# A change to a kernel

A Trainium2 kernel in raw Bass. Each change is traced through the code before it is run; then its result is given, and at the end why.

## The inputs

The reference program's inputs, by name, type and shape:

~~~text
x: float32 [3125, 256]
src: int32 [53125]
dst: int32 [53125]
edge_type_200: int32 [53125]
edge_weight: float32 [53125]
L0_gnn_Ws: float32 [4, 256, 64]
L0_gnn_bs: float32 [4, 64]
L0_gnn_aw: float32 [4, 129]
L0_gnn_ab: float32 [4]
L0_ffn_gate_w: float32 [256, 16]
L0_ffn_gate_b: float32 [16]
L0_ffn_w1: float32 [16, 256, 512]
L0_ffn_w2: float32 [16, 256, 512]
L0_ffn_w3: float32 [16, 512, 256]
L1_gnn_rel_emb: float32 [200, 256]
L1_gnn_weight_neighbor: float32 [256, 256]
L1_gnn_a: float32 [768, 1]
L1_gnn_W3: float32 [768, 768]
L1_gnn_loop_weight: float32 [256, 256]
L1_gnn_evolve_loop_weight: float32 [256, 256]
L1_ffn_attention_mask: float32 [8, 1, 1, 256]
L1_ffn_wr: float32 [256, 1]
L1_ffn_br: float32 [1]
L1_ffn_w1: float32 [256, 1024]
L1_ffn_b1: float32 [1024]
L1_ffn_w2: float32 [1024, 256]
L1_ffn_b2: float32 [256]
~~~

## The kernel

This version passes the check below. Parts that the changes do not touch are left out, as marked.

~~~python
from contextlib import ExitStack
import numpy as np
import concourse.bass as bass
from concourse import mybir
F32 = mybir.dt.float32
F32R = mybir.dt.float32r
BF16 = mybir.dt.bfloat16
I32 = mybir.dt.int32
U16 = mybir.dt.uint16
U8 = mybir.dt.uint8
ALU = mybir.AluOpType
ACT = mybir.ActivationFunctionType
AXX = mybir.AxisListType.X
N = 3125
E = 53125
D = 256
NT = 25
# ... lines 18 to 20 left out
ET = 440
EP = 128 * EC + 128
NG = ET // 4
NG0 = 107
DUMP = N + 128
PADID = 60000.0
NX = 16
MT = 64
# ... lines 29 to 35 stand in the diff
KK = 1561
WEX = 3072
GW = 458
UT = 13
FH = 1024
ROWB = 5 * 128
FTW = 2 * 264
def constants():
# ... lines 44 to 48 left out
    c = {
        "ident": np.eye(128),
        "lowtri": (p[None, :] <= p[:, None]),
        "strict": (p[:, None] < p[None, :]),
        "ones": np.ones((128, 128)),
# ... lines 54 to 65 left out
        "sixteenths": np.broadcast_to(16.0 ** -f[:4], (128, 4)),
        "outside": np.where(np.arange(25)[None, :] * 128 + p[:, None] < N, 0.0, -1e30),
        "due": np.broadcast_to([sum(d <= g for d in DUE) for g in range(NG0)], (128, NG0)),
    }
    at, off = {}, 0
    for k, v in c.items():
        at[k] = (off, v.shape[1])
        off += v.shape[1]
    return np.concatenate([v.astype(np.float32) for v in c.values()], axis=1), at
CONST, CONST_AT = constants()
SP, POOL = "sp", "pool"
# ... lines 77 to 92 left out
        after = [a for a in after if a is not None]
# ... lines 94 to 100 left out
        return self(self.eng.dma_start, out, in_, after=after, sem=sem, inc=16, **kw)
    def own(self, fn, *after):
        self.items.append((fn, (), {}, [a for a in after if a is not None], None, 0))
    def last(self):
        return (self.sem, self.sem.n)
    def emit(self, items=None, seen=None):
        seen = {} if seen is None else seen
        for op, args, kw, after, sem, inc in self.items if items is None else items:
# ... lines 109 to 124 left out
def build(nc, A, out, upto=99):
    ctx = ExitStack()
    with ctx:
        nsem = [0]
        def sb(name, shape, dt=F32, cx=ctx):
            nsem[0] += 1
            return cx.enter_context(nc.sbuf_tensor(f"{name}_{nsem[0]}", shape, dt))
        def ps(name, shape, cx, dt=F32):
            nsem[0] += 1
            return cx.enter_context(nc.psum_tensor(f"{name}_{nsem[0]}", shape, dt))
# ... lines 135 to 137 left out
        free = {SP: [], POOL: []}
        def sems(n, cx, kind=SP):
            got = [free[kind].pop() if free[kind] else sem() for _ in range(n)]
# ... lines 141 to 145 left out
        vec, act, pe, pool, sp = nc.vector, nc.scalar, nc.tensor, nc.gpsimd, nc.sync
        V, S, T, P, Y = (Queue(e, sem(k)) for e, k in ((vec, "v"), (act, "s"), (pe, "t"), (pool, "p"), (sp, "y")))
        everyone = (V, S, T, P, Y)
        def act_copy(out_, in_, *after, **kw):
            return S(act.activation, out_, in_, ACT.Copy, after=after, **kw)
        def barrier():
            return [q.last() for q in everyone]
        flags = {}
        def load_flags(names, ready):
            for q in everyone:
                def run(q=q):
                    for n in names:
                        if (id(q), n) not in flags:
                            flags[id(q), n] = q.eng.alloc_register(f"more{n}")
                        q.eng.reg_load(flags[id(q), n], more[0:1, n:n + 1])
                q.own(run, *ready)
        def conditional(n, body):
# ... lines 163 to 167 left out
            kept = [(q.items, q.sem) for q in everyone]
# ... lines 169 to 171 left out
            done = barrier() + [(new, new.n) for new, _ in own.values()]
# ... lines 173 to 182 left out
        def C(name, rows=128, cols=None):
            o, w = CONST_AT[name]
            return cst[0:rows, o:o + (cols or w)]
        ident = C("ident")
        iota = C("iota")
        xs = sb("xs", [128, NT, D])
# ... lines 189 to 191 left out
        more = sb("more", [1, 5], I32)
# ... lines 193 to 225 left out
        def sort_records(ph, vflag, rec_out, rec, b0, first, PSC, pre):
# ... lines 227 to 229 left out
            off = sb("off", [128, 2], F32, ph)
            xv, xt, xs_ = sem(), sem(), sem()
            flag = vflag[1]
# ... lines 233 to 266 left out
            def tensor():
                for j in range(26):
                    pe.wait_ge(xv.h, at_total[j])
                    pe.matmul(PSC, C("strict"), off[:, 0:1], start=True, stop=True).then_inc(xt.h, 1)
# ... lines 271 to 278 left out
        def prologue(front):
            FT, AS, eterm, smd = front["FT"], front["AS"], front["eterm"], front["smd"]
            ph = ExitStack()
            with ph:
# ... lines 283 to 301 left out
                xn = sb("xn", [128, 3, D], F32, ph)
# ... lines 303 to 305 left out
                PT = ps("pt", [128, 2, 512], ph)
# ... lines 307 to 359 left out
                st = {}
# ... lines 361 to 363 left out
                def t_transpose(j):
                    for k in range(2):
                        bi_["tr", j] = T(pe.transpose, PT[:, j % 2, 128 * k:128 * k + 128], xn[:, j % 3, 128 * k:128 * k + 128],
                                         ident, after=[bi_["n", j], cst_in, bi_.get(("ev", j - 2))])
# ... lines 368 to 398 left out
                for i in range(12):
                    j = 1 + i
                    junk[i] = V(vec.tensor_scalar, jk[:, i % 3, :], f0[:], float(128 * j), None, ALU.is_lt, ALU.add,
                                accum_out=cnt[:, j:j + 1], after=[junk.get(i - 3), b_t])
# ... lines 403 to 405 left out
                    ct_[i] = S(act.activation, jk[:, 3 + i % 3, :], f0[:], ACT.Sign, bias=C("below")[:, j:j + 1],
                               accum_out=cnt[:, j:j + 1], after=[f_t, cst_in, ct_.get(i - 3)])
                t = V(vec.scalar_tensor_tensor, jk[:, 0, :], b0[:, 0:EC], 0.0, b0[:, 1:EC + 1], ALU.add, ALU.is_gt,
                      accum_out=cnt[:, 25:26], after=[junk[9], b_t])
# ... lines 410 to 424 left out
                V(vec.tensor_copy, oner[:], C("ones", 2))
# ... lines 426 to 487 left out
                gs = sems(4, ph, POOL)
                gat = []
                for g in range(4):
                    n = 128 if g < 3 else ET - 384
                    gat.append(P(pool.indirect_dma_start, R[0:n, g].rearrange("p s a -> p (s a)"), None, rec_d,
                                 bass.IndirectOffsetOnAxis(ap=qi[0:n, g:g + 1], axis=0), after=[qt, rec_out, z6], sem=gs[g], inc=16))
# ... lines 494 to 548 left out
                return barrier() + [jr_in, rows_out]
        def gnn0_loop(front, bar):
            FT, AS, eterm, smd = front["FT"], front["AS"], front["eterm"], front["smd"]
            ph = ExitStack()
            with ph:
# ... lines 554 to 564 left out
                PT = ps("pt", [128, 2, 512], ph)
# ... lines 566 to 570 left out
                ready = front["ready"] + bar
# ... lines 572 to 597 left out
                def feats(t):
# ... lines 599 to 606 left out
                    for c in range(2):
                        def mm(c=c):
# ... lines 609 to 621 left out
                def weight(p):
# ... lines 623 to 626 left out
                    k["w", p] = S(act.activation, FW[:, p % 4, :, 256:260], sc[:, p % 2, 1].rearrange("p (i h) -> p i h", i=2), ACT.Exp,
                                  scale=-0.05, after=[k["rl", p], k.get(("cb", 2 * p - 7))])
                def scale(p):
                    b = 2 * p % 4
                    k["sc", p] = V(vec.tensor_tensor, FW[:, p % 4, :, 0:256].rearrange("p i (h c) -> p i h c", h=4),
                                   PF[:, b:b + 2, 0:256].rearrange("p i (h c) -> p i h c", h=4),
                                   FW[:, p % 4, :, 256:260].unsqueeze(3).to_broadcast([128, 2, 4, 64]), ALU.mult, after=[k["w", p], k["c", p]])
# ... lines 634 to 658 left out
                def groups(a, b):
                    end[0] = b
                    for g in range(a, a + NB - 1):
                        load(g)
                    high(a)
                    high2(a)
                    onehot(a)
                    scores(a)
                    product(a)
                    sources(2 * a)
                    onehot(a + 1)
                    high(a + 1)
                    ahead(2 * a)
                    high2(a + 1)
                    for p in range(2 * a, 2 * b + 2):
                        g = p // 2
                        if p % 2 == 0:
                            sources(p + 1)
                            ahead(p + 1)
                        if p > 2 * a + 1:
                            for t in (2 * p - 4, 2 * p - 3):
                                combine(t)
                                scatter(t)
                        if p % 2 == 0:
                            scores(g + 1)
                            load(g + NB - 1)
                            product(g + 1)
                            if g < b:
                                index(g)
                                onehot(g + 2)
                                index2(g)
                        else:
                            sources(p + 1)
                            high(g + 2)
                            ahead(p + 1)
                            high2(g + 2)
                    return [k["out", t] for t in range(4 * b - 8, 4 * b)]
# ... lines 696 to 698 left out
                return barrier() + done
        def x1_stage(mo, g1, bar):
            ph = ExitStack()
            with ph:
# ... lines 703 to 712 left out
                gs = sem()
# ... lines 714 to 716 left out
                k, st = {}, {}
# ... lines 718 to 765 left out
                xn = sb("xn", [128, NT, D], F32, ph)
# ... lines 767 to 775 left out
                with fx:
# ... lines 777 to 784 left out
                    PT = ps("pt", [128, 4, 512], fx)
# ... lines 786 to 809 left out
                    def norm(j):
                        k["n", j] = normalize(xn[:, j], j, st, *bar)
                    def store(j):
                        k["st", j] = Y.dma(tn_d[128 * j:128 * j + 128, :], xn[:, j], ts[j % 4], k["n", j])
                    def transpose(j):
                        for c in range(2):
                            k["tr", j] = T(pe.transpose, PT[:, j % 4, 128 * c:128 * c + 128], xn[:, j, 128 * c:128 * c + 128], ident,
                                           after=[k["n", j], k.get(("lg", j - 4))])
                    def evac(j):
                        k["ev", j] = act_copy(xT[:, j % 3].rearrange("p k t -> p (k t)"), PT[:, j % 4, 0:256], k["tr", j], k.get(("mm", j - 3)))
# ... lines 820 to 837 left out
                    def at(f, j):
                        if 0 <= j < NT:
                            f(j)
# ... lines 841 to 889 left out
                PR = ps("pr", [128, 2, 512], ph)
                V(vec.tensor_scalar, w1[:, 7], C("valid"), -9000.0, 9000.0, ALU.mult, ALU.add, after=bar)
                WX, RP, s3b = g1["WX"], g1["RP"], g1["s3b"]
                done = [k["x", NT - 1], k["ev", NT - 1], k["b", NT - 1], k["mm", NT - 1], k["wa", 5]]
# ... lines 894 to 975 left out
                la = sb("la", [128, BY_OTHERS, 128], BF16, ph)
# ... lines 977 to 1045 left out
                V(vec.tensor_copy, t1[:, 2], PS[:, 0:MT], after=[sl["last"]])
# ... lines 1047 to 1054 left out
                return barrier() + tn_out
        def expert_weights(mo, *ready):
            WR, row, k, regs, wsm = mo["WR"], mo["row"], mo["k"], {}, [[sem() for _ in range(3)] for _ in range(3)]
            def weights(u, end):
                if u >= end:
                    return
                def rows():
# ... lines 1062 to 1068 left out
                for c, name in enumerate(("L0_ffn_w1", "L0_ffn_w2", "L0_ffn_w3")):
# ... lines 1070 to 1073 left out
                    free = ((("sa", u - 3, 0), ("sd", u - 3, 0)), (("sa", u - 3), ("sp", u - 3, 0)), (("sd", u - 3), ("sp", u - 3)))[c]
                    k["w", u, c] = Y(dma, sem=wsm[u % 3][c], inc=16, after=[k.get(f) for f in free])
# ... lines 1076 to 1083 left out
        def experts(mo, g1, bar):
            ph = ExitStack()
            with ph:
# ... lines 1087 to 1094 left out
                PH = ps("ph", [128, 2, 2, 512], ph)
# ... lines 1096 to 1103 left out
                def if_first(q, u, name, count, body):
# ... lines 1105 to 1108 left out
                    def run():
# ... lines 1110 to 1113 left out
                        with eng.If_ne(r[2], 0):
                            o = eng.snap(r[0], min_val=0, max_val=2 * WEX)
                            w = eng.snap(r[1], min_val=0, max_val=4 * WEX)
                            def raw(c):
# ... lines 1118 to 1126 left out
                            body(raw, hi, lo, wait)
# ... lines 1128 to 1134 left out
                def split_a(u):
                    free = k.get(("h2", u - 3))
                    def body(raw, hi, lo, wait):
                        wait(free, k["w", u, 0])
                        act.activation(hi(0), raw(0), ACT.Copy).then_inc(k["sa", u][0].h, 1)
                        wait(k["w", u, 1])
                        act.activation(hi(1), raw(1), ACT.Copy).then_inc(k["sa", u][0].h, 1)
                    if_first(S, u, "sa", ssa, body)
                def split_d(u):
                    free = k.get(("om", u - 3))
                    def body(raw, hi, lo, wait):
                        wait(k["sa", u, 0])
                        vec.tensor_tensor(lo(0), raw(0), hi(0).bitcast(F32), ALU.subtract).then_inc(k["sd", u][0].h, 1)
                        wait(free, k["w", u, 2])
                        vec.tensor_copy(hi(2), raw(2)).then_inc(k["sd", u][0].h, 1)
                    if_first(V, u, "sd", ssd, body)
                def split_p(u):
                    def body(raw, hi, lo, wait):
                        wait(k["sa", u])
                        pool.tensor_tensor(lo(1), raw(1), hi(1).bitcast(F32), ALU.subtract).then_inc(k["sp", u][0].h, 1)
                        wait(k["sd", u])
                        pool.tensor_tensor(lo(2), raw(2), hi(2).bitcast(F32), ALU.subtract).then_inc(k["sp", u][0].h, 1)
# ... lines 1157 to 1218 left out
                    last = sb("last", [1, ET], I32, ph)
# ... lines 1220 to 1274 left out
                done = tiles(0, MT0, lambda s: s)
                load_flags([1], bar)
                conditional(1, rest)
                return barrier() + done
        def x2_stage(mo, g1, bar):
            ph = ExitStack()
            with ph:
                YB = sb("YB", [128, 4, 2, D], F32, ph)
                xn = sb("xn", [128, 3, D], F32, ph)
                TB = sb("TB", [128, 4, 258], F32, ph)
                s2f = sb("s2f", [128, 3, NT], F32, ph)
                PT = ps("pt", [128, 2, 512], ph)
                PF = ps("pf", [128, 3, 512], ph)
                ys, ts = sems(4, ph), sems(4, ph)
                prob, HT, s2p = mo["prob"], g1["HT"], g1["s2p"]
                k, st = {}, {}
# ... lines 1291 to 1299 left out
                def norm(j):
                    k["n", j] = normalize(xn[:, j % 3], j, st, k.get(("tr", j - 3)))
                def transpose(j):
                    for c in range(2):
                        k["tr", j] = T(pe.transpose, PT[:, j % 2, 128 * c:128 * c + 128], xn[:, j % 3, 128 * c:128 * c + 128], ident,
                                       after=[k["n", j], k.get(("ev", j - 2)), *bar])
                def evac(j):
                    k["ev", j] = act_copy(HT[:, :, 128 * j:128 * j + 128], PT[:, j % 2, 0:256].rearrange("p (k t) -> p k t", k=2), k["tr", j])
                def product(j):
                    for c in range(2):
                        k["mm", j] = T(pe.matmul, PF[:, j % 3, 0:258], HT[:, c, 128 * j:128 * j + 128], g1["WX"][:, c, :], start=c == 0,
                                       stop=c == 1, after=[k["ev", j], k.get(("tb", j - 3))])
                def table(j):
                    k["tb", j] = act_copy(TB[:, j % 4], PF[:, j % 3, 0:258], k["mm", j], k.get(("st", j - 4)), k.get(("s2", j - 4)))
                def store(j):
                    k["st", j] = Y.dma(tab_d[128 * j:128 * j + 128, :], TB[:, j % 4, 0:257], ts[j % 4], k["tb", j])
                    k["s2", j] = V(vec.tensor_copy, s2f[:, 0, j:j + 1], TB[:, j % 4, 257:258], after=[k["tb", j]])
                for f in pipeline(NT, load, lambda j: None, lambda j: add(j, 0), lambda j: add(j, 1), lambda j: norm_stats(j, [k["x", j]], st),
                                  lambda j: norm_aggr(j, st), lambda j: norm_scale(j, st), *[lambda j: None] * 2, norm, transpose,
                                  evac, product, table, store):
# ... lines 1320 to 1326 left out
                return barrier() + [k["st", j] for j in range(NT - 4, NT)]
        def gnn1_loop(g1, ff, bar):
            ph = ExitStack()
            with ph:
# ... lines 1331 to 1333 left out
                RR = sb("RR", [128, NR, GW], F32, ph)
                TD = sb("TD", [128, 2, 200], F32, ph)
                OF = sb("OF", [128, 8, 128], F32, ph)
                LW = sb("LW", [128, 2, 2, D], F32, ph)
                zr = sb("zr", [128, GW], F32, ph)
                sc = sb("sc", [128, 2, 6, 4], F32, ph)
                gix = sb("gix", [128, ET], I32, ph)
                PA = ps("pa", [128, 4, 512], ph)
                P2 = ps("p2", [128, 2, 512], ph)
                PL = ps("pl", [128, 2, 512], ph)
                AGG, HT, s2p, s3e = (g1[n] for n in ("AGG", "HT", "s2p", "s3e"))
                jr = jrows[:].rearrange("o k t -> o (k t)").rearrange("o (g a i) -> o g a i", a=4, i=4)
                ls = sem()
                Y.dma(LW[:, :, 0], A["L1_gnn_loop_weight"].rearrange("(k p) c -> p k c", p=128), ls, *bar)
                lw_in = Y.dma(LW[:, :, 1], A["L1_gnn_evolve_loop_weight"].rearrange("(k p) c -> p k c", p=128), ls, *bar)
                pre = V(vec.tensor_tensor, gix[:], mcol[:, 1, :], maskc[:], ALU.mult, after=bar)
                z = V(vec.memset, zr[:], 0.0, after=bar)
                za = V(vec.memset, PA[:], 0.0, after=bar)
                one = V(vec.memset, RR[:, :, GW - 1:GW], 1.0, after=bar)
# ... lines 1353 to 1359 stand in the diff
                    if g < end[0]:
                        k["bc", g] = Y.dma(BC[:, g % NB], rows_d[4 * g:4 * g + 4, 0:128].partition_broadcast(128), bs[g % NB], *bar,
                                           k.get(("oh", g - NB)))
                def gather(t):
                    if t < 4 * end[0]:
                        k["ga", t] = P(pool.indirect_dma_start, RR[:, t % NR, 0:257], None, tab_d, bass.IndirectOffsetOnAxis(ap=gix[:, t:t + 1], axis=0),
                                       after=[*bar, pre, k.get(("acc", t - NR))], sem=gs[t % NR], inc=16)
# ... lines 1367 to 1370 left out
                def dst_scores(g):
# ... lines 1372 to 1380 left out
                    for i in range(4):
                        def mm(i=i):
                            return pe.matmul(P2[:, g % 2, 3 * i:3 * i + 3], OD[:, g % 3, i, :], s2f[:, bass.ds(regs["j"][i], 3)],
                                             start=i == 0, stop=i == 3, skip_group_check=True)
                        k["s2", g] = T(mm, after=[k["oh", g], k.get(("sr", g - 2))])
                def alpha(g):
# ... lines 1387 to 1389 left out
                    def start():
                        k["sr", g] = V(vec.tensor_reduce, q[:, 0], P2[:, g % 2, 0:12].rearrange("p (i c) -> p i c", c=3), AXX, ALU.add,
                                       after=[k["s2", g], k.get(("of", 4 * g - 5))])
                        k["sg", g] = V(vec.tensor_tensor, q[:, 1], RR[:, w:w + 4, 256], s3e[:, 4 * g:4 * g + 4], ALU.add,
                                       after=[k["ga", 4 * g + i] for i in range(4)] + [g1["s3"][4 * g + 3]])
                    def total():
                        k["sg", g] = V(vec.tensor_tensor, q[:, 2], q[:, 0], q[:, 1], ALU.add, after=[k["sg", g], k["sr", g]])
                    def leaky():
                        k["sg", g] = V(vec.scalar_tensor_tensor, q[:, 3], q[:, 2], 0.01, q[:, 2], ALU.mult, ALU.max, after=[k["sg", g]])
                        k["ex", g] = S(act.activation, q[:, 4], q[:, 3], ACT.Exp, after=[k["sg", g]])
                    def inverse():
                        k["sg", g] = V(vec.reciprocal, q[:, 5], q[:, 4], after=[k["ex", g]])
                    def ratio():
                        k["al", g] = V(vec.tensor_tensor, q[:, 0], q[:, 4], q[:, 5], ALU.mult, after=[k["sg", g], k["sr", g]])
                    return [start, total, leaky, inverse, ratio]
# ... lines 1405 to 1419 left out
                def accumulate(t):
# ... lines 1421 to 1427 left out
                    def mm():
# ... lines 1429 to 1437 left out
                def close(p):
                    sev, v0 = sv[0], sv[0].n
                    free = [k["acc", 2 * p], k["acc", 2 * p + 1]], list(x3["read"])
                    def run():
                        for i in range(2):
                            t = (2 * p + i) % 4
                            with act.If_ne(regs["e"][8 + t], 0):
                                for x, n in [free[0][i], *free[1]]:
                                    act.wait_ge(x.h, n)
                                b = PA[:].rearrange("p b c -> p (b c)")[:, bass.ds(act.snap(regs["e"][t], min_val=0, max_val=3 * 512), GW)]
                                a = AGG[:].rearrange("p j c -> p (j c)")[:, bass.ds(act.snap(regs["e"][4 + t], min_val=0, max_val=(NT - 1) * GW), GW)]
# ... lines 1449 to 1455 left out
                    S.own(run, z)
                    k["cl", p] = sev.up(4)
                    x3["closed"] = [(sev, v0 + 3)]
                def groups(a, b):
# ... lines 1460 to 1474 left out
                    for g in range(a, b):
                        if g == NG0 - 2:
                            load_flags([0, 3], bar)
                        load(g + NB - 1)
                        start, total, leaky, inverse, ratio = alpha(g + 1)
# ... lines 1480 to 1482 left out
                        total()
                        types(4 * g + 10)
                        leaky()
                        if g > a:
                            close(2 * g - 1)
                        relation_scores(g1, 2, bar)
                        inverse()
# ... lines 1490 to 1520 stand in the diff
            XO = sb("XO", [128, XR, D], F32, cx)
# ... lines 1522 to 1527 stand in the diff
            AGG, RP, HT = g1["AGG"], g1["RP"], g1["HT"]
# ... lines 1529 to 1563 stand in the diff
                k["ag", j] = V(vec.bn_aggr, mv[:, j, :], bst[:, j, :], after=[k["bs", j]])
            def root(a, b):
                t = V(vec.tensor_scalar, rstd[:, a:b], mv[:, a:b, 1], 1e-5, None, ALU.add, after=[k["ag", b - 1]])
                k["sq", a] = S(act.activation, rstd[:, a:b], rstd[:, a:b], ACT.Sqrt, after=[t])
            def scale(a, b):
                t = V(vec.reciprocal, rstd[:, a:b], rstd[:, a:b], after=[k["sq", a]])
                V(vec.scalar_tensor_tensor, nmr[:, a:b], mv[:, a:b, 0], -1.0, rstd[:, a:b], ALU.mult, ALU.mult, after=[t])
                t = V(vec.tensor_scalar, rp1[:, a:b], rstd[:, a:b], 1.0, None, ALU.add)
                for j in range(a, b):
                    k["ln", j] = t
            def norm(j):
                k["n", j] = S(act.activation, xn[:, j % XB, 0:D], XO[:, j % XR], ACT.Identity, bias=nmr[:, j:j + 1], scale=rstd[:, j:j + 1],
                              after=[k["ln", j], k.get(("st", j - XB)), k.get(("w", j - XB))])
            def shifted(j):
                k["x", j] = S(act.activation, xn[:, j % XB, D + 1:], XO[:, j % XR], ACT.Identity, bias=nmr[:, j:j + 1], scale=rp1[:, j:j + 1],
                              after=[k.get(("st", j - XB))])
            def weigh(j):
# ... lines 1581 to 1586 stand in the diff
                r = 128 if j < NT - 1 else NL
                Y.dma(tw_d[128 * j:128 * j + 128, :], xn[:, j % XB, 0:D + 1], ts[j % XB], k["n", j], k["b", j])
                k["st", j] = Y.dma(out["out"][128 * j:128 * j + r, :], xn[0:r, j % XB, D + 1:], ts[j % XB], k["x", j])
# ... lines 1590 to 1620 stand in the diff
                at(V, g + 1, scale, a, b)
                for j in range(a, b if b < 22 else a):
# ... lines 1623 to 1638 stand in the diff
                    kept = dict(k)
                    k.clear()
                    for q in everyone:
                        q.own(lambda: None, *before)
                    for a in range(0, EARLY, 5):
                        b = min(a + 5, EARLY)
                        for j in range(a, b):
                            transpose(j)
                            evac(j)
                            relations(j)
                            loops(j, 0)
                            loops(j, 1)
                            for f in (degree, relu, loop_a, loop_b, stats, aggr):
                                f(j)
                        root(a, b)
                        scale(a, b)
# ... lines 1655 to 1722 stand in the diff
            with ph:
                wt, gidx, gs, TH, ST = (ff[n] for n in ("wt", "gidx", "gs", "TH", "ST"))
                fraw = sb("fraw", [128, 4096], F32, ph)
                fh, fl = ff["fh"], ff["fl"]
                raw_in = []
                for c, v in enumerate((A["L1_ffn_w1"].rearrange("(k p) f -> p k f", p=128), A["L1_ffn_w2"].rearrange("(k p) f -> p k f", p=128))):
                    raw_in.append(Y.dma(fraw[:, 2048 * c:2048 * c + 2048].rearrange("p (k f) -> p k f", k=2 + 6 * c), v, sem(), *bar))
                s_ = sem()
                for c in range(8):
                    Y.dma(ff["b1"][:, c:c + 1], A["L1_ffn_b1"][128 * c:128 * c + 128].rearrange("(p o) -> p o", o=1), s_, *bar)
                b_in = Y.dma(ff["b2"][:], A["L1_ffn_b2"].partition_broadcast(128), s_, *bar)
                def split(c, q):
# ... lines 1735 to 1742 stand in the diff
                jk = sb("jk", [128, 16], F32, ph)
                x_ = sb("x_", [128, 1], F32, ph)
                rc = sb("rc", [128, 1], F32, ph)
                mask = sb("mask", [128, NT], F32, ph)
                onb = sb("onb", [128, 128], BF16, ph)
                ib = sb("ib", [128, 128], BF16, ph)
# ... lines 1749 to 1753 left out
                EO = sb("EO", [128, NT, UT], BF16, ph)
                EF = sb("EF", [128, NT, 2, UT], BF16, ph)
                L = sb("L", [128, NT, 128], BF16, ph)
                LA = sb("LA", [128, 2, 128], F32, ph)
                PQ = ps("pq", [128, 3, 512], ph)
                zt = P(pool.memset, cu[:], 0.0, after=bar)
# ... lines 1760 to 1765 stand in the diff
                    if total is not None:
                        t = T(pe.matmul, PQ[:, 1, 1:2], C("ones"), rc[:], start=True, stop=True)
                    V(vec.tensor_copy, cu[:, 0, 16:], mask[:], after=z)
                    c = 0
                    for i in (1, 2, 4, 8, 16):
                        V(vec.tensor_tensor, cu[:, 1 - c, 16:], cu[:, c, 16:], cu[:, c, 16 - i:16 - i + NT], ALU.add)
                        c = 1 - c
                    V(vec.scalar_tensor_tensor, pi[:, 0], cu[:, c, 16:], PQ[:, 1, 0:1], pen[:], ALU.add, ALU.add, after=[t])
                    if total is not None:
                        k["bad"] = V(vec.tensor_scalar, total, PQ[0:1, 1, 1:2], float(KK), None, ALU.not_equal)
# ... lines 1776 to 1783 left out
                    for j in range(NT):
                        if j % 5 == 4:
                            t = S(act.activation, LA[:, j // 5 % 2], ib[:], ACT.Abs, bias=pf[:, 2, j:j + 1], scale=-1.0, after=[lo, k.get(("la", j - 10))])
                            k["l", j] = k["la", j] = S(act.activation, L[:, j], LA[:, j // 5 % 2], ACT.Relu, bias=1.0, scale=-1.0, after=[t])
# ... lines 1788 to 1798 left out
                V(vec.scalar_tensor_tensor, d[:, 0], wt[:], gs[:, 3:4], C("outside"), ALU.subtract, ALU.add, after=[ready, *bar])
                c = 0
                for r in range(4):
                    V(vec.tensor_tensor, ge[:, 0:15], d[:, c].unsqueeze(1).to_broadcast([128, 15, NT]),
                      TH[:, r].unsqueeze(2).to_broadcast([128, 15, NT]), ALU.is_ge)
                    v = V(vec.tensor_reduce, cb[:, 0:15], ge[:, 0:15], AXX, ALU.add)
                    t = T(pe.matmul, PQ[:, 0, 0:15], onb[:], cb[:, 0:15], start=True, stop=True, after=[v, zt])
                    V(vec.scalar_tensor_tensor, jk[:, 0:15], PQ[:, 0, 0:15], float(KK), ST[:, r:r + 1].to_broadcast([128, 15]), ALU.is_ge, ALU.mult,
                      accum_out=x_[:], after=[t])
                    V(vec.tensor_scalar, d[:, 1 - c], d[:, c], x_[:], None, ALU.subtract)
                    c = 1 - c
                k["rc"] = V(vec.tensor_scalar, mask[:], d[:, c], 0.0, None, ALU.is_ge, ALU.add, accum_out=rc[:])
                k["g"] = places(more[0:1, 4:5], [zt])
                load_flags([4], [k["bad"]])
                split(2, V)
                split(3, V)
                before = barrier()
                def longer(swap):
# ... lines 1817 to 1825 left out
                    kept = dict(k)
# ... lines 1827 to 1865 left out
                return [*bar, *stored, k["g"]], barrier() + [b_in]
        def ffn(ff, tokens):
            chosen, bar = tokens
            ph = ExitStack()
            with ph:
# ... lines 1871 to 1878 left out
                PH = ps("ph", [128, 3, 512], ph)
                PO = ps("po", [128, 2, 512], ph)
                gs, ss = sems(UT, ph, POOL), sems(4, ph, POOL)
                kept = [128 if u < UT - 1 else KK - 128 * (UT - 1) for u in range(UT)]
                rows = [n + n % 2 for n in kept]
                k = {}
                TERMS = ((0, 0), (0, 1), (1, 0))
                for u in range(UT):
                    r = rows[u]
                    k["g", u] = P(pool.indirect_dma_start, XG[0:r, u, :], None, tw_d, bass.IndirectOffsetOnAxis(ap=gidx[0:r, u:u + 1], axis=0),
                                  after=chosen, sem=gs[u], inc=16)
# ... lines 1890 to 1914 left out
                def down(u):
# ... lines 1916 to 1923 left out
                    k["oo", u] = act_copy(OO[0:r, u % 4], O1[0:r, u % 2], k["o1", u], k.get(("so", u - 4)), scale=XG[0:r, u, D:D + 1])
                    k["so", u] = P(pool.indirect_dma_start, out["out"], bass.IndirectOffsetOnAxis(ap=gidx[0:kept[u], u:u + 1], axis=0),
                                   OO[0:kept[u], u % 4], None, compute_op=ALU.add, after=[k["oo", u]], sem=ss[u % 4], inc=16)
# ... lines 1927 to 1950 left out
        g1 = {"WX": sb("WX", [128, 2, 258]), "RP": sb("RP", [128, 2, D]), "s3b": sb("s3b", [128, 200]), "s3e": sb("s3e", [128, ET]),
# ... lines 1952 to 1956 left out
        if upto >= 2:
            bar = x1_stage(mo, g1, bar)
        if upto >= 3:
            bar = experts(mo, g1, bar)
        wx.close()
        ff = {"cx": ExitStack(), "wt": sb("wt", [128, NT]), "br": sb("br", [128, 1]), "gidx": sb("fgidx", [128, UT], I32),
              "gs": sb("gs", [128, 4]), "wa": sb("wa", [128, 20]), "TH": sb("TH", [128, 4, 15]), "ST": sb("ST", [128, 4])}
        hx = ExitStack()
        with hx:
            if upto >= 4:
                g1["HT"] = sb("HT", [128, 2, NP], F32, hx)
                g1["s2p"] = sb("s2p", [128, NT, 3], BF16, hx)
# ... lines 1969 to 1974 stand in the diff
                for n, sh_, dt in (("fh", [128, 4096], F32R), ("fl", [128, 4096], F32R), ("b1", [128, 8], F32), ("b2", [128, D], F32),
                                  ("XG", [128, UT, D + 1], F32)):
                    ff[n] = sb(n, sh_, dt, ff["cx"])
                ffn(ff, select(ff, tokens))
        if upto == 1:
            Y.dma(out["mcol"], mcol[:], sem(), *bar)
            Y.dma(out["JR"], jrows[0:1, JNODE, :], sem(), *bar)
            Y(sp.dma_start, out["rows"].rearrange("(a b) c -> a (b c)", a=128),
              rows_d.rearrange("(a b) c -> a (b c)", a=128), after=bar, sem=sem(), inc=16)
        if upto == 5:
            Y.dma(out["x3"], xs[:].rearrange("p j d -> p (j d)"), sem(), *bar)
        if upto == 4:
            Y.dma(out["x2"], xs[:].rearrange("p j d -> p (j d)"), sem(), *bar)
        if upto == 2:
            Y.dma(out["x1"], xs[:].rearrange("p j d -> p (j d)"), sem(), *bar)
        with nc.Block() as block:
# ... lines 1991 to 2000 left out
            def _(e):
                S.emit()
# ... lines 2003 to 2025 left out
~~~

## The check

Each version is built for the chip and then run in the instruction-level simulator with its race detector on. The run must end, and the outputs must be finite and agree with the reference within bounds. A version can fail by a data race, a semaphore race, a deadlock, NaN or inf, wrong values, a read of memory that it has not written, or a refusal by the build. The simulator fills memory that was never written with NaN and refuses most reads of bytes that still belong to an earlier tile.

## Change 1, to the kernel above

~~~diff
--- before.py
+++ after.py
@@ -29,7 +29,7 @@
 MT0 = 58
 SPLIT = (12, 19, 22)
 BY_OTHERS = 10
-EARLY = 24
+EARLY = 23
 DUE = [int(4.365 * (j + 1) + 2) for j in range(EARLY)]
 XR = 10
 XB = 6
@@ -1353,7 +1353,7 @@
                 gs, bs = sems(NR, ph, POOL), sems(NB, ph)
                 sev = sem()
                 k, regs = {}, {}
-                x3 = x3_part(g1, ff, LW, lw_in, (PL, P2), ph, bar)
+                x3 = x3_part(g1, ff, LW, lw_in, (PL, P2, PA), ph, bar)
                 early = x3["early"]
                 end, sv = [NG0], [sev]
                 def load(g):
@@ -1490,31 +1490,35 @@
                         onehot(g + 3)
                         ratio()
                         relation_scores(g1, g % 2, bar)
-                        early(g, T)
                         early(g, V)
                         early(g, S)
-                        early(g + 0.5, T)
                         accumulate(4 * g)
                         accumulate(4 * g + 1)
                         close_rows(g)
                         close(2 * g)
                         accumulate(4 * g + 2)
                         accumulate(4 * g + 3)
+                        early(g, T)
                         types(4 * g + 9)
                         for i in range(4):
                             dsts(4 * g + 4 + i)
                             gather(4 * g + NR + i)
                         early(g + 0.5, V)
                         types(4 * g + 11)
+                        if g + 1 < b:
+                            x3["sr"] = [k["sr", g + 1]]
+                        early(g + 0.75, T)
                         early(g, Y)
                     close(2 * b - 1)
                     return x3["closed"]
                 def rest(swap):
                     sv[0] = swap(sev)
-                    return groups(NG0, NG)
+                    groups(NG0, NG)
+                    x3["again"]()
                 done = groups(0, NG0)
+                kept = dict(x3)
                 conditional(0, rest)
-                x3["closed"] = done
+                x3.update(kept)
                 return x3["finish"]()
         def x3_part(g1, ff, LW, lw_in, banks, cx, bar):
             CT = sb("CT", [128, 2, 256], F32, cx)
@@ -1522,6 +1526,7 @@
             xn = sb("xn", [128, XB, 2 * D + 1], F32, cx)
             jk = sb("jk", [128, 3, D], F32, cx)
             raw = sb("raw", [128, 4], F32, cx)
+            cz = sb("cz", [128, 2 + EARLY], F32, cx)
             dg = sb("dg", [128, 2, NT], F32, cx)
             rp1 = sb("rp1", [128, NT], F32, cx)
             wrb = sb("wrb", [128, D], F32, cx)
@@ -1529,35 +1534,46 @@
             ts, ws = sems(XB, cx), sem()
             Y.dma(wrb[:], A["L1_ffn_wr"].rearrange("d o -> (d o)").partition_broadcast(128), ws, *bar)
             w_in = Y.dma(ff["br"][:], A["L1_ffn_br"].partition_broadcast(128), ws, *bar)
-            x3 = {"read": [], "closed": []}
-            (PL, PT), PG = (banks[0][:, 0], banks[0][:, 1]), banks[1][:, 0]
-            PR = PT[:, 256:512]
+            x3 = {"read": [], "closed": [], "sr": []}
             k = {}
+            def PL(j, a=0, b=512):
+                return (banks[1][:, 1] if j == NT - 1 else banks[0][:, 0])[:, a:b]
+            def PT(j, a=0, b=256):
+                return (banks[1][:, 0] if j == NT - 1 else banks[0][:, 1])[:, a:b]
+            def PR(j):
+                return PT(j, 256, 512)
+            def free(j, *names):
+                return x3["sr"] if j == NT - 1 else [k.get((n, j - 1)) for n in names]
             def transpose(j):
-                T(pe.transpose, PT[:, 0:128], AGG[:, j, 257:385], ident, after=[*x3["closed"], k.get(("ev", j - 1)), k.get(("rx", j - 1))])
-                k["tr", j] = T(pe.transpose, PT[0:72, 128:256], AGG[:, j, 385:457], ident)
+                T(pe.transpose, PT(j, 0, 128), AGG[:, j, 257:385], ident, after=[*x3["closed"], *free(j, "ev", "rx"), x3.get("mean")])
+                k["tr", j] = T(pe.transpose, PT(j)[0:72, 128:256], AGG[:, j, 385:457], ident)
             def evac(j):
-                act_copy(CT[:, j % 2, 0:128], PT[:, 0:128], k["tr", j], k.get(("mm", j - 2)))
-                k["ev", j] = act_copy(CT[0:72, j % 2, 128:256], PT[0:72, 128:256])
-            def loops(j, c):
-                k["pl", j] = T(pe.matmul, PL, HT[:, c, 128 * j:128 * j + 128], LW[:, c].rearrange("p a b -> p (a b)"), start=c == 0, stop=c == 1,
-                               after=[lw_in, k.get(("lb", j - 1))])
+                act_copy(CT[:, j % 2, 0:128], PT(j, 0, 128), k["tr", j], k.get(("mm", j - 2)))
+                k["ev", j] = act_copy(CT[0:72, j % 2, 128:256], PT(j)[0:72, 128:256])
+            def evac_v(j):
+                V(vec.tensor_copy, CT[:, j % 2, 0:128], PT(j, 0, 128), after=[k["tr", j], k.get(("mm", j - 2))])
+                k["ev", j] = V(vec.tensor_copy, CT[0:72, j % 2, 128:256], PT(j)[0:72, 128:256])
+            def loops(j, c, w=2):
+                k["pl", j] = T(pe.matmul, PL(j, 0, 256 * w), HT[:, c, 128 * j:128 * j + 128], LW[:, c, 0:w].rearrange("p a b -> p (a b)"),
+                               start=c == 0, stop=c == 1, after=[lw_in, *free(j, "lb")])
             def relations(j):
-                T(pe.matmul, PR, ident, AGG[:, j, 0:256], start=True, stop=False, after=[k["ev", j], k.get(("rx", j - 1)), *x3["closed"]])
-                T(pe.matmul, PR, CT[:, j % 2, 0:128], RP[:, 0], start=False, stop=False)
-                k["mm", j] = T(pe.matmul, PR, CT[0:72, j % 2, 128:256], RP[0:72, 1], start=False, stop=True)
+                T(pe.matmul, PR(j), ident, AGG[:, j, 0:256], start=True, stop=False, after=[*free(j, "rx"), *x3["closed"]])
+                T(pe.matmul, PR(j), CT[:, j % 2, 0:128], RP[:, 0], start=False, stop=False, after=[k["ev", j]])
+                k["mm", j] = T(pe.matmul, PR(j), CT[0:72, j % 2, 128:256], RP[0:72, 1], start=False, stop=True)
             def degree(j):
                 V(vec.tensor_scalar, dg[:, 0, j:j + 1], AGG[:, j, GW - 1:GW], 0.0, None, ALU.is_gt, after=x3["closed"])
                 k["dg", j] = V(vec.tensor_scalar, dg[:, 1, j:j + 1], AGG[:, j, GW - 1:GW], 0.0, None, ALU.is_le)
             def relu(j):
-                k["rx", j] = V(vec.scalar_tensor_tensor, XO[:, j % XR], PR, 0.0, xs[:, j, :], ALU.max, ALU.add,
+                k["rx", j] = V(vec.scalar_tensor_tensor, XO[:, j % XR], PR(j), 0.0, xs[:, j, :], ALU.max, ALU.add,
                                after=[k["mm", j], k.get(("n", j - XR)), k.get(("x", j - XR))])
             def loop_a(j):
-                k["la", j] = V(vec.scalar_tensor_tensor, XO[:, j % XR], PL[:, 0:256], dg[:, 0, j:j + 1], XO[:, j % XR], ALU.mult, ALU.add,
+                k["la", j] = V(vec.scalar_tensor_tensor, XO[:, j % XR], PL(j, 0, 256), dg[:, 0, j:j + 1], XO[:, j % XR], ALU.mult, ALU.add,
                                after=[k["rx", j], k["pl", j], k["dg", j]])
             def loop_b(j):
-                k["lb", j] = V(vec.scalar_tensor_tensor, XO[:, j % XR], PL[:, 256:512], dg[:, 1, j:j + 1], XO[:, j % XR], ALU.mult, ALU.add,
+                k["lb", j] = V(vec.scalar_tensor_tensor, XO[:, j % XR], PL(j, 256, 512), dg[:, 1, j:j + 1], XO[:, j % XR], ALU.mult, ALU.add,
                                after=[k["la", j]])
+            def loop_in(j):
+                k["lb", j] = V(vec.tensor_tensor, XO[:, j % XR], PL(j, 0, 256), XO[:, j % XR], ALU.add, after=[k["rx", j], k["pl", j]])
             def stats(j):
                 k["bs", j] = V(vec.bn_stats, bst[:, j, :], XO[:, j % XR], after=[k["lb", j]])
             def aggr(j):
@@ -1581,6 +1597,9 @@
                 k["w", j] = V(vec.scalar_tensor_tensor, jk[:, j % 3], xn[:, j % XB, 0:D], 1.0, wrb[:], ALU.mult, ALU.mult,
                               accum_out=raw[:, j % 4:j % 4 + 1], after=[k["n", j], w_in, k.get(("w", j - 3)), k.get(("b", j - 4))])
             def bias(j):
+                S(act.activation, ff["wt"][:, j:j + 1], raw[:, j % 4:j % 4 + 1], ACT.Identity, bias=ff["br"][:], after=[k["w", j]])
+                k["b", j] = S(act.activation, xn[:, j % XB, D:D + 1], raw[:, j % 4:j % 4 + 1], ACT.Identity, bias=ff["br"][:])
+            def bias_v(j):
                 V(vec.tensor_scalar, ff["wt"][:, j:j + 1], raw[:, j % 4:j % 4 + 1], ff["br"][:], None, ALU.add, after=[k["w", j]])
                 k["b", j] = V(vec.tensor_scalar, xn[:, j % XB, D:D + 1], raw[:, j % 4:j % 4 + 1], ff["br"][:], None, ALU.add)
             def store(j):
@@ -1590,31 +1609,19 @@
             plan = {}
             def at(q, g, f, *args):
                 plan.setdefault((id(q), g), []).append((f, args))
-            for j in range(EARLY - 1):
+            last = NT - 1
+            guess, choice = {}, ff["guess"]
+            for j in range(EARLY):
                 g = DUE[j]
                 at(T, g, transpose, j)
-                at(T, g, loops, j, 0)
+                at(T, g, loops, j, 0, 1)
                 at(S, g + 1, evac, j)
-                at(T, g + 1, loops, j, 1)
-                at(V, g + 1, degree, j)
+                at(T, g + 1, loops, j, 1, 1)
                 at(T, g + 2, relations, j)
                 at(V, g + 3, relu, j)
-                at(V, g + 3.5, loop_a, j)
-                at(V, g + 3.5, loop_b, j)
+                at(V, g + 3.5, loop_in, j)
                 at(V, g + 5, stats, j)
                 at(V, g + 6, aggr, j)
-            j, g = EARLY - 1, NG0 - 1
-            at(T, g, transpose, j)
-            at(T, g, loops, j, 0)
-            at(T, g, loops, j, 1)
-            at(V, g, degree, j)
-            at(S, g, evac, j)
-            at(T, g + 0.5, relations, j)
-            at(V, g + 1, relu, j)
-            at(V, g + 1, loop_a, j)
-            at(V, g + 1, loop_b, j)
-            at(V, g + 2, stats, j)
-            at(V, g + 3, aggr, j)
             for a, b in [(0, 5), (5, 10), (10, 15), (15, 20), (20, 22)]:
                 g = min(DUE[b - 1] + 7, NG0 - 1)
                 at(V, g, root, a, b)
@@ -1623,16 +1630,41 @@
                     at(S, g + 2 + j - a, norm, j)
                     at(S, g + 2 + j - a, shifted, j)
                     at(V, g + 3 + j - a, weigh, j)
-                    at(V, g + 4 + j - a, bias, j)
+                    at(S, g + 4 + j - a, bias, j)
                     at(Y, g + 5 + j - a, store, j)
+            def count_none():
+                guess["c"] = V(vec.tensor_scalar, cz[:, 2:2 + EARLY], AGG[:, 0:EARLY, GW - 1], 0.0, None, ALU.is_le, ALU.add, accum_out=cz[:, 1:2],
+                               after=x3["closed"])
+            def total():
+                guess["t"] = V(vec.tensor_reduce, cz[:, 0:1], ff["wt"][:, 0:20], AXX, ALU.add, after=[k["b", 19]])
+            def all_total():
+                guess["m"] = T(pe.matmul, PT(0, 0, 2), C("ones"), cz[:, 0:2], start=True, stop=True, after=[guess["c"], guess["t"], *free(EARLY, "rx")])
+            def mean():
+                V(vec.tensor_tensor, more[0:1, 3:4], more[0:1, 3:4], PT(0, 1, 2)[0:1], ALU.max, after=[guess["m"]])
+                x3["mean"] = choice["mean"](PT(0, 0, 1))
+                choice["off"]()
+            def flag():
+                load_flags([3], [x3["mean"]])
+            g = NG0 - 1
+            at(V, g - 2, count_none)
+            at(T, g - 1.25, loops, last, 0)
+            at(T, g - 1.25, loops, last, 1)
+            at(V, g - 1, total)
+            at(T, g - 0.25, all_total)
+            at(T, g - 0.25, loops, EARLY, 0)
+            at(T, g - 0.25, loops, EARLY, 1)
+            at(V, g, mean)
+            at(V, g, degree, EARLY)
+            at(T, g + 0.75, flag)
             def early(g, q):
                 for f, args in plan.get((id(q), g), ()):
                     f(*args)
-                    if f in (transpose, relations, degree):
+                    if f in (transpose, relations, degree, count_none):
                         x3["read"] = [x for x in x3["read"] if x[0] is not q.sem] + [q.last()]
             def finish():
                 for g in range(NG0, NG0 + 4):
                     early(g, V)
+                    early(g, S)
                     early(g, Y)
                 before = barrier() + [k["st", j] for j in range(20 - XB, 20)]
                 def redo(swap):
@@ -1655,68 +1687,86 @@
                         for j in range(a, min(b, 20)):
                             for f in (norm, shifted, weigh, bias, store):
                                 f(j)
+                    loops(EARLY, 0)
+                    loops(EARLY, 1)
                     k.clear()
                     k.update(kept)
                 conditional(3, redo)
-                last = NT - 1
+                j = EARLY
+                transpose(j)
+                choice["spread"](banks[2][:, 1, 0:1], x3["closed"])
+                evac_v(j)
+                root(j - 1, j)
+                relations(j)
                 transpose(last)
                 degree(last)
-                evac(last)
+                evac_v(last)
+                relations(last)
+                S_read = T.last()
+                for i in range(20, j - 1):
+                    norm(i)
+                relu(j)
+                scale(j - 1, j)
+                norm(j - 1)
+                loop_a(j)
+                weigh(20)
+                loop_b(j)
+                weigh(21)
+                relu(last)
+                stats(j)
+                loop_a(last)
+                aggr(j)
+                loop_b(last)
+                root(j, last)
+                choice["rows"]()
+                stats(last)
+                scale(j, last)
+                norm(j)
+                aggr(last)
+                root(last, NT)
+                weigh(22)
+                bias_v(20)
+                bias_v(21)
+                scale(last, NT)
+                norm(last)
+                bar = [q.last() for q in (V, S, T, P)]
+                weigh(j)
+                bias_v(22)
+                for i in range(20, NT):
+                    shifted(i)
+                bias_v(j)
+                weigh(last)
+                bias_v(last)
+                for i in range(20, NT):
+                    store(i)
+                return bar, [k["st", j] for j in range(NT - XB, NT)], V.last()
+            def again():
+                t = k["pl", last]
                 loops(last, 0)
                 loops(last, 1)
-                choice = guess(ff, PG, k["b", 19])
-                choice[0]()
-                root(22, last)
-                scale(22, last)
-                for j in range(20, last):
-                    norm(j)
-                relations(last)
-                choice[1]()
-                weigh(20)
-                weigh(21)
-                relu(last)
-                bias(20)
-                loop_a(last)
-                bias(21)
-                loop_b(last)
-                choice[2]()
-                weigh(22)
-                stats(last)
-                weigh(23)
-                aggr(last)
-                bias(22)
-                root(last, NT)
-                bias(23)
-                scale(last, NT)
-                norm(last)
-                for j in range(20, NT):
-                    shifted(j)
-                weigh(last)
-                bias(last)
-                for j in range(20, NT):
-                    store(j)
-                return barrier(), [k["st", j] for j in range(NT - XB, NT)], k["b", last]
-            x3["early"], x3["finish"] = early, finish
+                k["pl", last] = t
+            x3["early"], x3["finish"], x3["again"] = early, finish, again
             return x3
-        def guess(ff, PG, ready):
+        def threshold(ff):
             gs, wa, wt = ff["gs"], ff["wa"], ff["wt"]
             n, k = 20 * 128, {}
-            def mean():
-                k["s"] = V(vec.tensor_reduce, gs[:, 0:1], wt[:, 0:20], AXX, ALU.add, after=[ready])
-                k["m"] = T(pe.matmul, PG[:, 0:1], C("ones"), gs[:, 0:1], start=True, stop=True, after=[k["s"]])
-                k["u"] = V(vec.tensor_scalar, gs[:, 1:2], PG[:, 0:1], 1 / n, None, ALU.mult, after=[k["m"]])
+            def mean(total):
+                k["u"] = V(vec.tensor_scalar, gs[:, 1:2], total, 1 / n, None, ALU.mult)
+                return k["u"]
+            def off():
                 k["u"] = V(vec.tensor_scalar, wa[:], wt[:, 0:20], gs[:, 1:2], None, ALU.subtract, after=[k["u"]])
                 k["u"] = V(vec.scalar_tensor_tensor, wa[:], wa[:], -1.0, wa[:], ALU.mult, ALU.max, after=[k["u"]])
                 k["u"] = V(vec.tensor_reduce, gs[:, 2:3], wa[:], AXX, ALU.add, after=[k["u"]])
-            def spread():
-                k["m"] = T(pe.matmul, PG[:, 1:2], C("ones"), gs[:, 2:3], start=True, stop=True, after=[k["u"]])
+            def spread(bank, after):
+                k["b"] = bank
+                k["m"] = T(pe.matmul, bank, C("ones"), gs[:, 2:3], start=True, stop=True, after=[k["u"], *after])
             def rows():
                 c = 1.2533 / n
-                t = V(vec.tensor_scalar, ff["ST"][:], C("sixteenths"), PG[:, 1:2], 0.5 / 16 * c, ALU.mult, ALU.mult, after=[k["m"]])
-                V(vec.tensor_scalar, gs[:, 3:4], PG[:, 1:2], -0.25 * c, gs[:, 1:2], ALU.mult, ALU.add)
+                t = V(vec.tensor_scalar, ff["ST"][:], C("sixteenths"), k["b"], 0.5 / 16 * c, ALU.mult, ALU.mult, after=[k["m"]])
+                V(vec.tensor_scalar, gs[:, 3:4], k["b"], -0.25 * c, gs[:, 1:2], ALU.mult, ALU.add)
                 V(vec.tensor_tensor, ff["TH"][:], ff["ST"][:].unsqueeze(2).to_broadcast([128, 4, 15]),
                   iota[:, 1:16].unsqueeze(1).to_broadcast([128, 4, 15]), ALU.mult, after=[t])
-            return mean, spread, rows
+            return {"mean": mean, "off": off, "spread": spread, "rows": rows}
         def select(ff, tokens):
             bar, stored, ready = tokens
             ph = ExitStack()
@@ -1735,8 +1785,6 @@
                     part = slice(1024 * c, 1024 * c + 1024)
                     t = act_copy(fh[:, part], fraw[:, part], raw_in[c // 2], *bar)
                     q(q.eng.tensor_tensor, fl[:, part], fraw[:, part], fh[:, part].bitcast(F32), ALU.subtract, after=[t])
-                split(0, P)
-                split(1, P)
                 d = sb("d", [128, 2, NT], F32, ph)
                 ge = sb("ge", [128, 16, NT], BF16, ph)
                 cb = sb("cb", [128, 16], BF16, ph)
@@ -1760,6 +1808,8 @@
                 zt = P(pool.memset, onb[:], 1.0)
                 zt = P(pool.tensor_copy, ib[:], iota[:, 0:128])
                 zt = P(pool.tensor_scalar, jb[:], iota[:, 0:NT], 1.0, None, ALU.mult)
+                split(0, P)
+                split(1, P)
                 def places(total, z):
                     V(vec.tensor_scalar, pen[:], mask[:], -9000.0, 8999.0, ALU.mult, ALU.add)
                     t = T(pe.matmul, PQ[:, 1, 0:1], C("strict"), rc[:], start=True, stop=True, after=[k["rc"]])
@@ -1969,6 +2019,7 @@
                 g1["AGG"] = sb("AGG", [128, NT, GW], F32, hx)
                 bar = x2_stage(mo, g1, bar)
             if upto >= 5:
+                ff["guess"] = threshold(ff)
                 tokens = gnn1_loop(g1, ff, bar)
         if upto >= 6:
             with ff["cx"]:
~~~

### Trace

**Step 1. The diff in order.**
- `EARLY` 24 to 23: `DUE` has 23 entries, so the `due` constant and `cz` follow it.
- `x3_part` also receives `PA`.
- In `groups`, `early(g, T)` moves behind the accumulates, `early(g + 0.75, T)` is added, and `x3["sr"]` is kept.
- `rest` calls `again`, and `x3` is restored after the conditional.
- `PL`, `PT` and `PR` become functions. Tile 24 uses P2 banks 1 and 0, other tiles use PL banks 0 and 1.
- `evac_v` is new. `loops` gains a width. In `relations` the `ev` wait moves from the first matmul to the second.
- `loop_in` replaces `loop_a`/`loop_b` in the early plan. `bias` moves to the scalar queue, and `bias_v` keeps the vector form.
- `count_none`, `total`, `all_total`, `mean` and `flag` use `cz`, `more[3]` and the PT bank.
- `finish` is reordered and returns a barrier taken partway through. `guess` becomes `threshold`.
- `select` issues `split(0, P)` and `split(1, P)` later.

**Step 2. Do the plan keys run?** DUE[22] = int(4.365·23+2) = 102. For tile 22, transpose is at 102, evac at 103, relations at 104, relu at 105, `loop_in` at 105.5, stats at 107 and aggr at 108. `finish` runs V keys 107 to 110. With g = 106, `g - 1.25` is 104.75, `g - 0.25` is 105.75 and `g + 0.75` is 106.75. All three are reached by `early(g + 0.75, T)`. For tile 19, DUE is 89 and the batch starts at 96, so norm is at 102, weigh at 103 and bias at 104. `total` at 105 finds `k["b", 19]`. No key is lost.

**Step 3. Early loops of tile 24 in P2 bank 1.** At g = 104, `x3["sr"] = [k["sr", g + 1]]` is sr 105. Group 105 is odd, so it used bank 1, and the reduce is its last reader. `loops(last)` waits on it. Later sr 106 covers bank 0, which `transpose(last)` uses. In the overflow branch, groups 108 and 109 reuse both banks, and `again` recomputes the product after sr 109. These accesses are ordered.

**Step 4. Tile 23 and the total.** `loops(EARLY)` at 105.75 waits for `lb` 22, set at V key 105.5. `all_total` writes PT columns 0:2 after `rx` 22, `guess["c"]` and `guess["t"]`. The vector engine reads both columns, and `transpose(23)` waits for `x3["mean"]`, which is later on V than the `more` write. `cz[:, 0:1]` and `cz[:, 1:2]` are both written before the matmul. The PSUM operand of the max is its only PSUM input, so it is legal.

**Step 5. Is the write of `more[3]` ordered against older reads?** At g = 105 `load_flags([0, 3], bar)` still puts a `reg_load` of `more[0:1, 3:4]` on every queue. At g = 106 V writes those bytes. The write waits for `guess["m"]`, a T matmul behind T's own load. For S, V's `inverse` at 105 waits for an exponential issued after S's load. For Y, the printed work after its load at 105 is `store(19)`, and V waits on no store before `mean`. No printed line orders Y's old read before V's write. The later reload corrects the value, so this is a possible race and nothing worse; whether the detector follows register loads is not shown.

**Step 6. `relations` and its bank.** The old first matmul had `after=[k["ev", j], ...]`. The new one is `T(pe.matmul, PR(j), ident, AGG[:, j, 0:256], start=True, stop=False, after=[*free(j, "rx"), *x3["closed"]])`; `ev` is waited on only by the next matmul. `PR(j)` is `PT(j, 256, 512)`, the same 2 KiB bank as the transposed columns 0:256.

Is the first matmul kept off that bank while the evacuation reads it? Trace `finish` for j = 23:
- T: two transposes write bank `banks[0][:, 1]`, columns 0:256.
- T: `spread` writes `banks[2][:, 1]`; it waits for `k["u"]` from `off`, issued on V before the evacuation, and for `closed`.
- V: `evac_v(23)` waits `k["tr", 23]`, then copies columns 0:128 and rows 0:72 of 128:256. `root` follows.
- T: the first `relations` matmul waits `rx` 22 and `closed`, both already met.

After the transposes, T has only `spread` before it writes columns 256:512. V begins its two copies on the same transpose completion. No wait on T names an increment of `evac_v`, so neither side is ordered.

**Step 7. Do disjoint columns save it?** The Trainium skill's PSUM page says a TensorE write and a VectorE or ScalarE read of one bank and quadrant at once collide, even at different columns, and asks for guarding by bank and quadrant. Both accesses cover quadrants 0 to 2 at least. The written words differ, but the bank is shared. The `ev` wait on the second matmul protects CT, but does not keep the first matmul's write off the bank.

The same happens at once for tile 24: `transpose(last)`, `evac_v(last)`, `relations(last)` in P2 bank 0, with `free` giving only sr 106. In the early plan, S evacuates at g+1 and T runs at g+2. The printed waits do not order those either, though an omitted wait in `accumulate` on a close could.

**Step 8. Remaining places.** `spread` in PA bank 1 waits for `closed`, and `rows` reads it before the returned `bar`. That `bar` precedes the last `weigh`, `shifted` and `store` calls, which still read `xn` and `XO`. `select` allocates after `hx` has closed, so `fh`, `fl`, `XG` and its tiles first fill the former HT and AGG space (about 71 KB). The rest reaches the start of the loop's phase, before RR or within it; its exact extent is not printed. The later Pool splits merely follow other Pool work. In `redo`, `loops(EARLY, 0)` and `(EARLY, 1)` restore the PL bank, inside the saved `k`.

**Step 9. Weighing.** The firmest finding is the unordered first matmul of `relations` against the evacuation of its own bank, present in `finish` on every run. The `more[3]` overwrite against Y's earlier register load is a second candidate of the same class. Values would probably be right, as columns are disjoint and flags are reloaded. The forecast is a data race reported as a PSUM bank conflict.

Verdict before the run: it fails with a data race (chance of passing: 20 in 100).

### Result

The version failed with a data race.

~~~text
PsumBankConflict: PSUM bank conflict (core 0): DVE READ(pl_274) and the earlier PE WRITE(pl_274) both use PSUM bank 7, partitions 0-31, and nothing orders them: the earlier instruction is PE instruction #5167 and engine DVE is only synchronized with PE instructions through #5165.
Prior Instruction I-59368 :  PE Matmult out=[dt.float32@pl_274_set+768:[[1024, 128], [1, 256]]] in=[dt.float32@AGG_256_set+10534:[[11450, 128], [1, 256]], dt.float32@cst_6_set:[[1086, 128], [1, 128]]] start_tensor_calc=True stop_tensor_calc=False tile_size=(128, 128) tile_position=(0, 0)  update:S[t3]++1
Current Instruction I-15273 : DVE TensorCopy wait:S[t3]>=5165 out=[dt.float32@CT_285_set+256:[[512, 128], [1, 128]]] in=[dt.float32@pl_274_set+512:[[1024, 128], [1, 128]]]  update:S[v1]++1
~~~

## Why change 1 failed

Another version passed the same check. Against the failing version:

~~~diff
--- before.py
+++ after.py
@@ -1557,8 +1557,8 @@
                 k["pl", j] = T(pe.matmul, PL(j, 0, 256 * w), HT[:, c, 128 * j:128 * j + 128], LW[:, c, 0:w].rearrange("p a b -> p (a b)"),
                                start=c == 0, stop=c == 1, after=[lw_in, *free(j, "lb")])
             def relations(j):
-                T(pe.matmul, PR(j), ident, AGG[:, j, 0:256], start=True, stop=False, after=[*free(j, "rx"), *x3["closed"]])
-                T(pe.matmul, PR(j), CT[:, j % 2, 0:128], RP[:, 0], start=False, stop=False, after=[k["ev", j]])
+                T(pe.matmul, PR(j), ident, AGG[:, j, 0:256], start=True, stop=False, after=[k["ev", j], *free(j, "rx"), *x3["closed"]])
+                T(pe.matmul, PR(j), CT[:, j % 2, 0:128], RP[:, 0], start=False, stop=False)
                 k["mm", j] = T(pe.matmul, PR(j), CT[0:72, j % 2, 128:256], RP[0:72, 1], start=False, stop=True)
             def degree(j):
                 V(vec.tensor_scalar, dg[:, 0, j:j + 1], AGG[:, j, GW - 1:GW], 0.0, None, ALU.is_gt, after=x3["closed"])
~~~

In `finish`, T issues the two transposes of tile 23, then `spread`, then `relations(j)`. V's `evac_v(j)` waits only on `k["tr", j]` (the other wait, `k.get(("mm", j - 2))`, is older). The message's counts match: the copy waits `S[t3]>=5165`, and the offending matmul is #5167, with one matmul, `spread`, between. AGG offset 10534 = 23·458 confirms tile 23.

That matmul is `T(pe.matmul, PR(j), ident, AGG[:, j, 0:256], ...)`. Change 1 took `k["ev", j]` off it and put it on the second matmul. It writes pl columns from 768, while the copy reads from 512. These are different columns of one 2 KiB bank, since `PR(j)` is `PT(j, 256, 512)`. Nothing orders the read and the write.

The repair puts `k["ev", j]` back on the first matmul. V's second copy sets it after the first copy, so both reads are done before T writes, and the later matmuls follow on T. This is a cure.

The deciding rule is the PSUM page's, repeated by the message: guard by bank and quadrant, not by address. The page measures TensorE-write against VectorE-read at disjoint columns as an error with wrong data, so a run on a chip would go wrong if the two overlap. That overlap was not run on a chip.

The trace in hindsight. Step 6 decided it: it names tile 23, the bank, the intervening `spread` and the missing wait, exactly the pair in the message; step 7 supplies the bank rule.

Recounted: DUE[22] = int(102.395) = 102, tile 19's bias key is 96+4+4 = 104, and AGG takes 25·458·4 = 45,800 bytes.

Step 5's doubt over `more[3]` is untouched by the repair, so the passing version has it, and the simulator did not object; nothing about the chip follows. Tile 24's pair in step 7 is closed by the same repaired line.

Step 7's early-plan remark, that the printed waits do not order the pair, overlooks one: the first matmul of `relations` also waits for `*x3["closed"]`, a count that `close` raises from S's queue and that was last set after the evacuation had been issued on S. How `close` raises `sev` is left out, but the message names tile 23 and no earlier tile. Step 8's address reuse rests on extents not printed.

To carry over. When a wait moves from the first to a later matmul of a group because only the later one reads the evacuated SBUF data, check whether the first writes the PSUM bank the evacuation is still reading, even in other columns.
